# Layer norm, multi-head attention and folded feed-forward, both added to input

A Trainium2 kernel in raw Bass, and a series of changes to it. Each change is traced through the code, then its result is given.

The kernel holds all of `x` in SBUF as `xacc`, normalises it tile by tile, splits the result into fp16 high and low parts, and keeps both the rows (`xn_hi`, `xn_lo`) and their transposes (`xT`) in 24 tile slots. Weights are folded, in part during the first periods of the pipeline described next: query and key into `a_ps`, value and output into `c32`, and both feed-forward matrices into `f32w`. A software pipeline of `PERIODS` steps then runs on PE, ACT, DVE and gpsimd, where each unit covers 128 queries of one head against 1024 keys: scores in six rotating PSUM banks, a maximum per query, exponentials, weighted sums, and adds into `xacc`. There is no automatic scheduling. Order between instructions comes from the engine queues and from counted semaphores, which also guard a DVE read of what an earlier DVE instruction wrote.

## The inputs

The reference program's inputs, by name, type and shape:

~~~text
L0_attn_x: float32 [8, 1024, 128]
L0_attn_proj_q: float32 [8, 128, 128]
L0_attn_proj_k: float32 [128, 128]
L0_attn_proj_v: float32 [128, 128]
L0_attn_proj_o: float32 [8, 128, 128]
L0_ffn_w1: float32 [8, 128, 512]
L0_ffn_w2: float32 [8, 512, 128]
~~~

## The kernel

This version passes the check below.

~~~python
import math
import concourse.bass as bass
from concourse import mybir
from contextlib import ExitStack
F32, F16, U32 = mybir.dt.float32, mybir.dt.float16, mybir.dt.uint32
ALU = mybir.AluOpType
ACT = mybir.ActivationFunctionType
AX_X, AX_XY = mybir.AxisListType.X, mybir.AxisListType.XY
P = 128
EPS = 1e-5
TINY = 2.0 ** -100
EXPONENT = 0x7F800000
LOG_BOOST = math.log(16.0)
def attention_ffn(nc, x, wq, wk, wv, wo, w1, w2, out):
    B, N, D = x.shape
    H = wq.shape[0]
    E, _, M = w1.shape
    assert D == P and N == 1024 and H == 8 and M == 512
    NT = N // P
    HT = NT // 2
    TILES = B * NT
    PAIRS = B * H
    BLOCKS = 2 * PAIRS
    UNITS = 4 * BLOCKS
    PERIODS = UNITS + 9
    MC = M // P
    YW = P + 2
    BANK = 512
    SB = 6
    PR = 4
    RING = 12
    KEEP = 3 * NT
    AHEAD = NT + 2
    FIRST_TILES = ((0, HT), (HT, HT), (NT, AHEAD - NT))
    x_tiles = x.rearrange("b (t p) d -> p (b t) d", p=P)
    out_tiles = out.rearrange("b (t p) d -> p (b t) d", p=P)
    ctx = ExitStack()
    with ctx:
        def sb(name, shape, dt):
            return ctx.enter_context(nc.sbuf_tensor(name, shape, dt))
        def pb(name, shape, dt=F32):
            return ctx.enter_context(nc.psum_tensor(name, shape, dt))
        def sem(name):
            return ctx.enter_context(nc.semaphore(name))
        xacc = sb("xacc", [P, TILES, D], F32)
        xn_hi = sb("xn_hi", [P, KEEP, D], F16)
        xn_lo = sb("xn_lo", [P, KEEP, D], F16)
        xT = sb("xT", [P, 2, KEEP * P], F16)
        xn32 = sb("xn32", [P, AHEAD, D], F32)
        stats = sb("stats", [P, AHEAD + 2, 6], F32)
        mean_var = sb("mean_var", [P, AHEAD + 2, 2], F32)
        var_eps = sb("var_eps", [P, AHEAD + 2], F32)
        rstd = sb("rstd", [P, AHEAD + 2], F32)
        minus_half = sb("minus_half", [P, AHEAD], F32)
        a_hi = sb("a_hi", [P, H, P], F16)
        a_lo = sb("a_lo", [P, H, P], F16)
        c_hi = sb("c_hi", [P, H, YW], F16)
        c_lo = sb("c_lo", [P, H, YW], F16)
        c32 = sb("c32", [P, H * P], F32)
        f32w = sb("f32w", [P, D], F32)
        f_hi = sb("f_hi", [P, D], F16)
        f_lo = sb("f_lo", [P, D], F16)
        amax = sb("amax", [P, 3], F32)
        amax_one = sb("amax_one", [1, 3], F32)
        ones_row = sb("ones_row", [1, P], F32)
        amax_floor = sb("amax_floor", [P, 3], F32)
        scale = sb("scale", [P, 3], F32)
        inv_scale = sb("inv_scale", [P, 3], F32)
        ident = sb("ident", [P, P], F32)
        ident16 = sb("ident16", [P, P], F16)
        centre = sb("centre", [P, P], F32)
        g_hi = sb("g_hi", [P, 2, BANK], F16)
        g_lo = sb("g_lo", [P, 2, BANK], F16)
        key_max = sb("key_max", [P, 2, P], F16)
        minus_max = sb("minus_max", [P, 2, P], F16)
        pr32 = sb("pr32", [P, PR, N], F32)
        pr_hi = sb("pr_hi", [P, RING, N], F16)
        pr_lo = sb("pr_lo", [P, RING, N], F16)
        t_hi = sb("t_hi", [P, BANK], F16)
        t_lo = sb("t_lo", [P, BANK], F16)
        recip = sb("recip", [P, 2, 2], F32)
        y_tmp = sb("y_tmp", [P, 2, 2, D], F32)
        ffn_tmp = sb("ffn_tmp", [P, D], F32)
        w1_sb = sb("w1_sb", [P, E, M], F32)
        w2_sb = sb("w2_sb", [P, E, MC, D], F32)
        w1T = sb("w1T", [P, E, M], F32)
        wkv = sb("wkv", [P, 2, P], F32)
        wkvT = sb("wkvT", [P, 2 * P], F32)
        wq_first = sb("wq_first", [P, H], F32)
        boost = sb("boost", [P, 1], F32)
        wq_sb = pr32[:, 0, :].rearrange("p (h k) -> p h k", h=H)
        wo_sb = pr32[:, 1, :].rearrange("p (h k) -> p h k", h=H)
        wqT = pr32[:, 2, :].rearrange("p (h d) -> p h d", h=H)
        woT = pr32[:, 3, :]
        s_ps = pb("s_ps", [P, SB * BANK])
        t_ps = pb("t_ps", [P, 2 * BANK])
        q_in, o_in, kv_in = sem("q_in"), sem("o_in"), sem("kv_in")
        x_in = [sem("x_in%d" % n) for n in range(5)]
        w1_in, w2_in = sem("w1_in"), sem("w2_in")
        consts, slot_set = sem("consts"), sem("slot_set")
        transposed, evacuated, kv_ready, folded, c_copied = (
            sem(n) for n in ("transposed", "evacuated", "kv_ready", "folded", "c_copied"))
        wq_first_ready = sem("wq_first_ready")
        amax_ready, amax_rowed, amax_found, amax_spread, scales_a, scales, hi_ready, weights_ready = (
            sem(n) for n in ("amax_ready", "amax_rowed", "amax_found", "amax_spread", "scales_a", "scales", "hi_ready",
                             "weights_ready"))
        ln_stats, ln_mean, ln_var, ln_rstd, ln_xn32, ln_hi, xn_ready = (
            sem(n) for n in ("ln_stats", "ln_mean", "ln_var", "ln_rstd", "ln_xn32", "ln_hi", "xn_ready"))
        xT_ps, xT_ready = sem("xT_ps"), sem("xT_ready")
        g_ps, g_hi_ready, g_lo_ready = sem("g_ps"), sem("g_hi_ready"), sem("g_lo_ready")
        high_done, keys_max, turned, max_found, rowed, bias_ready = (
            sem(n) for n in ("high_done", "keys_max", "turned", "max_found", "rowed", "bias_ready"))
        scores_ready, exp_done, p_hi_ready, p_lo_ready = (
            sem(n) for n in ("scores_ready", "exp_done", "p_hi_ready", "p_lo_ready"))
        pv_done, t_hi_ready, t_lo_ready = sem("pv_done"), sem("t_hi_ready"), sem("t_lo_ready")
        y_ps, y_recip, y_scaled, y_added = sem("y_ps"), sem("y_recip"), sem("y_scaled"), sem("y_added")
        ffn_ps, ffn_scaled, ffn_added = sem("ffn_ps"), sem("ffn_scaled"), sem("ffn_added")
        w1_turned, w1_evacuated, f_ps, f_copied = (
            sem(n) for n in ("w1_turned", "w1_evacuated", "f_ps", "f_copied"))
        stored = sem("stored")
        block = ctx.enter_context(nc.Block())
        def x_hi(tile, count=1):
            return xT[:, 0, (tile % KEEP) * P:(tile % KEEP + count) * P]
        def x_lo(tile, count=1):
            return xT[:, 1, (tile % KEEP) * P:(tile % KEEP + count) * P]
        def batch_tile(k):
            return (k // (2 * H)) * NT
        def query_tile(k):
            return batch_tile(k) + (k % 2) * HT
        def head(k):
            return (k // 2) % H
        def bank(u, half):
            at = (2 * u + half) % SB
            return s_ps[:, at * BANK:(at + 1) * BANK]
        def both_banks(u):
            at = (2 * u) % SB
            return s_ps[:, at * BANK:(at + 2) * BANK]
        a_ps = s_ps[:, 4 * BANK:6 * BANK]
        def c_ps(half):
            return s_ps[:, (2 + half) * BANK:(3 + half) * BANK]
        def first_turned(first):
            return (t_ps[:, BANK:2 * BANK] if first == 0 else s_ps[:, 3 * BANK:4 * BANK]).bitcast(F16)
        def summing(n):
            return (n + 1) // 4 - 2
        def sum_bank(k):
            return t_ps[:, (k % 2) * BANK:(k % 2 + 1) * BANK]
        W1_BANK, FOLD_BANK = 0, 1
        FOLDS = {4: 0, 5: 1}
        def turn_bank(n):
            return sum_bank(FOLD_BANK) if n < 4 else sum_bank(summing(n) + 1)
        def maxima_turned(u):
            if u % 4 == 2:
                return bank(u + 1, 1)[:, 0:P // 2].bitcast(F16)
            return turn_bank(u)[:, 0:P // 2].bitcast(F16)
        def maxima_row(u):
            return turn_bank(u + 1)[:, 2 * P:3 * P]
        def ffn_tile(n):
            pair, at = divmod(n, 8)
            late = pair - (PAIRS - NT)
            if at == 4:
                tile = pair - 2 if late < 0 else PAIRS - NT - 1 + 2 * late
            elif at == 0 and late >= 0:
                tile = PAIRS - NT - 2 + 2 * late
            else:
                return None
            return tile if 0 <= tile < TILES else None
        def turn_tile(n):
            pair, at = divmod(n, 8)
            if n == 4:
                return NT
            return pair + NT if at == 0 and pair >= 1 and pair + NT < TILES else None
        def ln_slot(tile):
            return AHEAD + tile % 2
        def ln_tile(pair):
            return pair + AHEAD if 0 <= pair and pair + AHEAD < TILES else None
        def projected(k):
            return bank(4 * (k - 1) + 2, 1) if k >= 1 else sum_bank(0)
        def head_part(k, g):
            return bank(4 * k + 12 + g, 1)
        SPREAD = {5: 1, 9: 2}
        def amax_row(n):
            return bank(0, 0)[0:1, 0:P] if n is None else bank(n + 1, 0)[0:1, 0:P]
        def amax_spread_ps(n):
            return bank(0, 1)[:, 0:1] if n is None else bank(n + 2, 0)[:, 0:1]
        def ffn_part(n):
            return bank(n + 1, 0)[:, 0:D]
        F_CENTRED = 7
        def turned_part(n):
            return bank(n + 1, 0)[:, 0:P].bitcast(F16)
        @block.sync
        def _(sp):
            sp.dma_start(wkv[:, 0, :], wk).then_inc(kv_in, 16)
            sp.dma_start(wkv[:, 1, :], wv).then_inc(kv_in, 16)
            sp.dma_start(xacc[:, 0:HT, :], x_tiles[:, 0:HT, :]).then_inc(x_in[0], 16)
            sp.dma_start(xacc[:, HT:NT, :], x_tiles[:, HT:NT, :]).then_inc(x_in[1], 16)
            sp.dma_start(wo_sb, wo.rearrange("h d v -> d h v")).then_inc(o_in, 16)
            sp.dma_start(xacc[:, NT:AHEAD, :], x_tiles[:, NT:AHEAD, :]).then_inc(x_in[2], 16)
            sp.dma_start(w1_sb[:, :, :], w1.rearrange("e h n -> h e n")).then_inc(w1_in, 16)
            sp.dma_start(xacc[:, AHEAD:2 * NT, :], x_tiles[:, AHEAD:2 * NT, :]).then_inc(x_in[3], 16)
            sp.dma_start(w2_sb[:, :, :, :], w2.rearrange("e (c p) d -> p e c d", p=P)).then_inc(w2_in, 16)
            sp.dma_start(xacc[:, 2 * NT:TILES, :], x_tiles[:, 2 * NT:TILES, :]).then_inc(x_in[4], 16)
            for b in range(B):
                for half in range(2):
                    k = 2 * (b * H + H - 1) + half
                    first = query_tile(k)
                    sp.wait_ge(ffn_added, first + HT)
                    sp.wait_ge(y_added, 2 * k + 2)
                    sp.dma_start(out_tiles[:, first:first + HT, :], xacc[:, first:first + HT, :]).then_inc(stored, 16)
            sp.wait_ge(stored, 16 * 2 * B)
        @block.gpsimd
        def _(pool):
            pool.memset(ident[:, :], 0.0).then_inc(consts, 1)
            pool.memset(minus_half[:, :], -0.5).then_inc(consts, 1)
            pool.wait_ge(consts, 1)
            pool.affine_select(out=ident[:, :], in_=ident[:, :], compare_op=ALU.not_equal, fill=1.0,
                               base=0, pattern=[[-1, P]], channel_multiplier=1).then_inc(consts, 1)
            pool.wait_ge(consts, 3)
            pool.tensor_copy(centre[:, :], ident[:, :]).then_inc(consts, 1)
            pool.wait_ge(consts, 5)
            pool.memset(centre[0:1, :], -1.0).then_inc(consts, 1)
            pool.wait_ge(consts, 6)
            pool.memset(centre[0:1, 0:1], 0.0).then_inc(consts, 1)
            def first_rstd(g):
                first, count = FIRST_TILES[g]
                pool.wait_ge(ln_var, g + 1)
                pool.tensor_tensor(rstd[:, first:first + count], var_eps[:, first:first + count],
                                   minus_half[:, 0:count], ALU.pow).then_inc(ln_rstd, count)
            def xn_low(tile, row, tiles):
                pool.wait_ge(ln_hi, tile + tiles)
                if tile:
                    pool.wait_ge(xn_ready, tile)
                at = tile % KEEP
                pool.tensor_tensor(xn_lo[:, at:at + tiles, 1:D], xn32[:, row:row + tiles, 1:D],
                                   xn_hi[:, at:at + tiles, 1:D], ALU.subtract).then_inc(xn_ready, tiles)
            first_rstd(0)
            first_rstd(1)
            xn_low(0, 0, HT)
            xn_low(HT, HT, HT)
            first_rstd(2)
            def normalise_next(tile):
                pool.wait_ge(ln_rstd, tile + 1)
                pool.wait_ge(ln_hi, tile)
                pool.wait_ge(xn_ready, tile)
                slot = ln_slot(tile)
                pool.tensor_scalar(xn32[:, 0, 1:D], xacc[:, tile, 1:D], mean_var[:, slot, 0:1],
                                   rstd[:, slot:slot + 1], ALU.subtract, ALU.mult).then_inc(ln_xn32, 1)
            def p_low(u):
                pool.wait_ge(p_hi_ready, u + 1)
                pool.tensor_tensor(pr_lo[:, u % RING, :], pr32[:, u % PR, :], pr_hi[:, u % RING, :], ALU.subtract)\
                    .then_inc(p_lo_ready, 1)
            def add_head(k, g, ffn_adds):
                tile = query_tile(k) + 2 * g
                acc = xacc[:, tile:tile + 2, :]
                if ffn_adds >= 1:
                    pool.wait_ge(ffn_added, ffn_adds)
                if k >= 1 or g >= 1:
                    pool.wait_ge(y_added, 2 * k + g)
                pool.wait_ge(y_scaled, 2 * k + g + 1)
                pool.tensor_tensor(acc, acc, y_tmp[:, g, :, :], ALU.add).then_inc(y_added, 1)
            def add_ffn(tile, head_adds):
                acc = xacc[:, tile, :]
                pool.wait_ge(y_added, head_adds)
                pool.wait_ge(ffn_scaled, tile + 1)
                pool.tensor_tensor(acc, acc, ffn_tmp[:, :], ALU.add).then_inc(ffn_added, 1)
            head_adds = ffn_adds = 0
            for n in range(PERIODS + 1):
                k, at = divmod(n, 4)
                if n == 2:
                    xn_low(NT, NT, AHEAD - NT)
                if 1 <= n < UNITS:
                    p_low(n - 1)
                if at == 0 and 0 <= k - 3 < BLOCKS:
                    add_head(k - 3, 0, ffn_adds)
                    head_adds += 1
                if (tile := ffn_tile(n)) is not None:
                    add_ffn(tile, head_adds)
                    ffn_adds += 1
                if at == 1 and 0 <= k - 3 < BLOCKS - 1:
                    add_head(k - 3, 1, ffn_adds)
                    head_adds += 1
                if (tile := ln_tile(n // 8 - 1)) is not None:
                    if n % 8 == 0:
                        slot = ln_slot(tile)
                        pool.wait_ge(ln_var, tile - AHEAD + len(FIRST_TILES) + 1)
                        pool.tensor_tensor(rstd[:, slot:slot + 1], var_eps[:, slot:slot + 1], minus_half[:, 0:1], ALU.pow)\
                            .then_inc(ln_rstd, 1)
                    if n % 8 == 1:
                        normalise_next(tile)
                    if n % 8 == 4:
                        xn_low(tile, 0, 1)
        @block.scalar
        def _(act):
            act.dma_start(wq_sb, wq.rearrange("h d k -> d h k")).then_inc(q_in, 16)
            act.wait_ge(consts, 3)
            act.activation(ident16[:, :], ident[:, :], ACT.Copy).then_inc(consts, 1)
            def split_high(tile, row, tiles):
                act.wait_ge(ln_xn32, tile + tiles)
                if tile > NT:
                    act.wait_ge(ln_hi, tile)
                at = tile % KEEP
                act.activation(xn_hi[:, at:at + tiles, 1:D], xn32[:, row:row + tiles, 1:D], ACT.Copy)\
                   .then_inc(ln_hi, tiles)
            def empty_w1(e):
                act.wait_ge(w1_turned, e + 1)
                act.activation(w1T[:, e, :], sum_bank(W1_BANK), ACT.Copy).then_inc(w1_evacuated, 1)
            def high_of_a(first, count):
                heads = a_ps.rearrange("p (h k) -> p h k", h=H)[:, first:first + count, :]
                act.activation(a_hi[:, first:first + count, :], heads, ACT.Copy, scale=inv_scale[:, 0:1])\
                   .then_inc(hi_ready, 1)
            def empty_c(half):
                act.wait_ge(folded, half + 2)
                act.activation(c32[:, half * BANK:(half + 1) * BANK], c_ps(half), ACT.Copy).then_inc(c_copied, 1)
            split_high(0, 0, HT)
            split_high(HT, HT, HT)
            act.wait_ge(transposed, 3)
            act.activation(woT, s_ps[:, N:2 * N], ACT.Copy).then_inc(evacuated, 1)
            act.wait_ge(scales, 1)
            high_of_a(0, 1)
            def g_high(k):
                act.wait_ge(g_ps, k + 1)
                act.activation(g_hi[:, k % 2, :], projected(k), ACT.Copy).then_inc(g_hi_ready, 1)
            def exponentials(u):
                act.wait_ge(scores_ready, u + 1)
                if u >= PR:
                    act.wait_ge(p_lo_ready, u - PR + 1)
                act.activation(pr32[:, u % PR, :], both_banks(u), ACT.Exp, bias=boost[:, 0:1], scale=scale[:, 0:1])\
                   .then_inc(exp_done, 1)
            def p_high(u):
                act.wait_ge(exp_done, u + 1)
                if u >= RING:
                    act.wait_ge(pv_done, (u - RING) // 4 + 1)
                act.activation(pr_hi[:, u % RING, :], pr32[:, u % PR, :], ACT.Copy).then_inc(p_hi_ready, 1)
            def t_high(k):
                act.wait_ge(pv_done, k + 1)
                if k >= 1:
                    act.wait_ge(y_ps, 2 * k)
                act.activation(t_hi[:, :], sum_bank(k), ACT.Copy).then_inc(t_hi_ready, 1)
            g_high(0)
            empty_c(0)
            high_of_a(1, H - 1)
            empty_c(1)
            for n in range(PERIODS):
                k, at = divmod(n, 4)
                if n < 4:
                    empty_w1(2 * n)
                if at == 1 and k + 1 < BLOCKS:
                    g_high(k + 1)
                if at == 2 and 0 <= k - 2 < BLOCKS:
                    t_high(k - 2)
                if 1 <= n <= UNITS:
                    exponentials(n - 1)
                if at == 2 and 2 <= n <= UNITS + 1:
                    p_high(n - 2)
                if at != 1 and 1 <= n <= UNITS:
                    p_high(n - 1)
                if n % 8 == 4 and (tile := ln_tile(n // 8 - 1)) is not None:
                    split_high(tile, 0, 1)
                if n == 7:
                    act.wait_ge(scales, 2)
                    act.activation(c_hi[:, :, 0:P], c32[:, :].rearrange("p (h k) -> p h k", h=H), ACT.Copy,
                                   scale=inv_scale[:, 1:2]).then_inc(hi_ready, 1)
        @block.tensor
        def _(pe):
            def three_pass(dst, lhs_hi, lhs_lo, rhs_hi, rhs_lo, start=True, stop=True):
                pe.matmul(dst, lhs_hi, rhs_hi, start=start, stop=False)
                pe.matmul(dst, lhs_hi, rhs_lo, start=False, stop=False)
                return pe.matmul(dst, lhs_lo, rhs_hi, start=False, stop=stop)
            def keep_going(count):
                for n in range(count):
                    pe.matmul(sum_bank(0).rearrange("p (n c) -> p n c", c=P), ident16[:, :],
                              ident16[:, :].unsqueeze(1).to_broadcast([P, 4, P]), start=True, stop=True)
            pe.wait_ge(consts, 7)
            keep_going(6)
            pe.wait_ge(kv_in, 32)
            for n in range(2):
                last = pe.matmul(t_ps[:, n * P:(n + 1) * P], wkv[:, n, :], centre[:, :], start=True, stop=True)
            last.then_inc(transposed, 1)
            pe.wait_ge(q_in, 16)
            for h in range(H):
                last = pe.transpose(s_ps[:, h * P:(h + 1) * P], wq_sb[:, h, :], ident[:, :])
            last.then_inc(transposed, 1)
            pe.wait_ge(kv_ready, 1)
            keep_going(5)
            pe.wait_ge(evacuated, 1)
            for h in range(H):
                last = pe.matmul(a_ps[:, h * P:(h + 1) * P], wqT[:, h, :], wkvT[:, 0:P], start=True, stop=True)
            last.then_inc(folded, 1)
            pe.wait_ge(o_in, 16)
            for h in range(H):
                last = pe.transpose(s_ps[:, N + h * P:N + (h + 1) * P], wo_sb[:, h, :], ident[:, :])
            last.then_inc(transposed, 1)
            def fold_c(half):
                pe.wait_ge(evacuated, 2)
                if half == 1:
                    pe.wait_ge(xT_ready, NT)
                pe.matmul(c_ps(half), wkvT[:, P:2 * P], woT[:, half * BANK:(half + 1) * BANK], start=True, stop=True)\
                  .then_inc(folded, 1)
            def turn_tiles(first):
                pe.wait_ge(xn_ready, first + HT)
                if first:
                    pe.wait_ge(evacuated, 2)
                for t in range(first, first + HT):
                    at = (t - first) * 2 * P
                    pe.transpose(first_turned(first)[:, at:at + P], xn_hi[:, t, :], ident16[:, :])
                    last = pe.transpose(first_turned(first)[:, at + P:at + 2 * P], xn_lo[:, t, :], ident16[:, :])
                last.then_inc(xT_ps, 1)
            def row_of_amax(weight, n):
                pe.wait_ge(amax_ready, weight + 1)
                pe.matmul(amax_row(n), amax[:, weight:weight + 1], ident[:, :], start=True, stop=True)\
                  .then_inc(amax_rowed, 1)
            def spread_amax(weight, n):
                pe.wait_ge(amax_found, weight + 1)
                pe.matmul(amax_spread_ps(n), ones_row[0:1, :], amax_one[0:1, weight:weight + 1], start=True, stop=True)\
                  .then_inc(amax_spread, 1)
            def turn_w1(e):
                if e == 0:
                    pe.wait_ge(w1_in, 16)
                    pe.wait_ge(g_lo_ready, 1)
                else:
                    pe.wait_ge(w1_evacuated, e)
                for c in range(MC):
                    last = pe.transpose(sum_bank(W1_BANK)[:, c * P:(c + 1) * P], w1_sb[:, e, c * P:(c + 1) * P], ident[:, :])
                last.then_inc(w1_turned, 1)
            def project(k):
                tile = query_tile(k)
                pe.wait_ge(xT_ready, tile + HT)
                three_pass(projected(k), a_hi[:, head(k), :], a_lo[:, head(k), :], x_hi(tile, HT), x_lo(tile, HT))\
                    .then_inc(g_ps, 1)
            def high_pass(u, half):
                k, j = divmod(u, 4)
                if half == 0:
                    if j == 0:
                        pe.wait_ge(g_hi_ready, k + 1)
                        pe.wait_ge(xT_ready, batch_tile(k) + NT)
                    if (tile := ffn_tile(u - 1)) is not None:
                        pe.wait_ge(ffn_scaled, tile + 1)
                    if (tile := turn_tile(u - 1)) is not None:
                        pe.wait_ge(xT_ready, tile + 1)
                    if u >= 3:
                        pe.wait_ge(exp_done, u - 2)
                    if u == 1:
                        pe.wait_ge(c_copied, 1)
                    if u == F_CENTRED + 1:
                        pe.wait_ge(f_copied, 2)
                    if u - 1 in SPREAD:
                        pe.wait_ge(amax_found, SPREAD[u - 1] + 1)
                    if u - 2 in SPREAD:
                        pe.wait_ge(scales, SPREAD[u - 2] + 1)
                else:
                    if j == 2 and k + 1 < BLOCKS:
                        pe.wait_ge(g_lo_ready, k + 2)
                    if j == 0 and k >= 3:
                        pe.wait_ge(y_scaled, 2 * (k - 3) + 1)
                    if j == 1 and k >= 3:
                        pe.wait_ge(y_scaled, 2 * (k - 3) + 2)
                    if j == 3:
                        pe.wait_ge(max_found, u)
                    if u == 1:
                        pe.wait_ge(c_copied, 2)
                dst = bank(u, half)
                keys = batch_tile(k) + half * HT
                for i in range(HT):
                    last = pe.matmul(dst[:, i * P:(i + 1) * P], x_hi(keys + i), g_hi[:, k % 2, j * P:(j + 1) * P],
                                     start=i == 0, stop=False, skip_group_check=True)
                if half == 1:
                    last.then_inc(high_done, 1)
            def low_passes(u):
                k, j = divmod(u, 4)
                pe.wait_ge(bias_ready, u + 1)
                if j == 0:
                    pe.wait_ge(g_lo_ready, k + 1)
                for t in range(NT):
                    dst = bank(u, t // HT)[:, (t % HT) * P:(t % HT + 1) * P]
                    pe.matmul(dst, x_hi(batch_tile(k) + t), g_lo[:, k % 2, j * P:(j + 1) * P],
                              start=False, stop=False, skip_group_check=True)
                    last = pe.matmul(dst, x_lo(batch_tile(k) + t), g_hi[:, k % 2, j * P:(j + 1) * P],
                                     start=False, stop=True, skip_group_check=True)
                last.then_inc(scores_ready, 1)
            def turn_keys_max(u):
                pe.wait_ge(keys_max, u + 1)
                if u >= 1:
                    pe.wait_ge(bias_ready, u)
                if u == 7:
                    pe.wait_ge(f_copied, 1)
                if u == 4:
                    pe.wait_ge(w1_evacuated, E)
                pe.transpose(maxima_turned(u), key_max[:, u % 2, :], ident16[:, :]).then_inc(turned, 1)
            def max_to_row(u):
                pe.wait_ge(max_found, u + 1)
                if u == 3:
                    pe.wait_ge(w1_evacuated, E)
                if u % 4 == 2 and summing(u) >= 0:
                    pe.wait_ge(t_lo_ready, summing(u) + 1)
                pe.matmul(maxima_row(u), minus_max[:, u % 2, :], ident16[:, :], start=True, stop=True)\
                  .then_inc(rowed, 1)
            def weigh(k, t, first, rest):
                tile = (batch_tile(k) + t) % KEEP
                at = (4 * k) % RING
                p_hi, p_lo = pr_hi[:, at:at + 4, t * P:(t + 1) * P], pr_lo[:, at:at + 4, t * P:(t + 1) * P]
                dst = sum_bank(k).rearrange("p (j c) -> p j c", j=4)
                if first:
                    if t == 0:
                        pe.wait_ge(p_lo_ready, 4 * k + 4)
                        if k >= 2:
                            pe.wait_ge(t_lo_ready, k - 1)
                        pe.wait_ge(bias_ready, min(4 * k + 6, UNITS))
                        if k == 1:
                            pe.wait_ge(f_copied, 1)
                    pe.matmul(dst, xn_hi[:, tile, :], p_hi, start=t == 0, stop=False)
                if rest:
                    pe.matmul(dst, xn_hi[:, tile, :], p_lo, start=False, stop=False)
                    done = pe.matmul(dst, xn_lo[:, tile, :], p_hi, start=False, stop=t == NT - 1)
                    if t == NT - 1:
                        done.then_inc(pv_done, 1)
            def fold_ffn(e):
                if e == 0:
                    pe.wait_ge(w2_in, 16)
                    pe.wait_ge(w1_evacuated, E)
                    pe.wait_ge(max_found, 4)
                    pe.wait_ge(bias_ready, 3)
                for c in range(MC):
                    last = pe.matmul(sum_bank(FOLD_BANK)[:, 0:D], w1T[:, e, c * P:(c + 1) * P], w2_sb[:, e, c, :],
                                     start=e == 0 and c == 0, stop=e == E - 1 and c == MC - 1)
                if e == E - 1:
                    last.then_inc(f_ps, 1)
            def chunk(n, place, first=True, rest=True):
                if n < 4 and rest:
                    turn_w1(2 * n + place)
                if n in FOLDS and rest:
                    for e in range(2):
                        fold_ffn(4 * FOLDS[n] + 2 * place + e)
                k, t = summing(n), 2 * ((n + 1) % 4) + 1 + place
                if t == NT:
                    k, t = k + 1, 0
                if 0 <= k < BLOCKS:
                    weigh(k, t, first, rest)
            def head_out(k, g):
                c_h, c_l = c_hi[:, head(k), :], c_lo[:, head(k), :]
                dst = head_part(k, g)
                for q in range(2):
                    cols = slice((2 * g + q) * P, (2 * g + q + 1) * P)
                    last = three_pass(dst[:, q * 256:q * 256 + YW], t_hi[:, cols], t_lo[:, cols], c_h, c_l)
                last.then_inc(y_ps, 1)
            def small_products(n):
                k, at = divmod(n, 4)
                if 2 <= n <= UNITS + 1:
                    pe.wait_ge(exp_done, n - 1)
                if n == 1:
                    pe.wait_ge(weights_ready, 2)
                if n == F_CENTRED:
                    pe.wait_ge(f_copied, 1)
                    pe.matmul(ffn_part(n), centre[:, :], f32w[:, :], start=True, stop=True).then_inc(f_ps, 1)
                if n in SPREAD:
                    row_of_amax(SPREAD[n], n)
                if n - 1 in SPREAD:
                    spread_amax(SPREAD[n - 1], n - 1)
                if at == 1 and k + 1 < BLOCKS:
                    project(k + 1)
                if at == 3 and 0 <= k - 2 < BLOCKS:
                    if k == 2:
                        pe.wait_ge(weights_ready, 3)
                    pe.wait_ge(t_lo_ready, k - 1)
                    if k >= 3:
                        pe.wait_ge(y_scaled, 2 * (k - 2))
                    head_out(k - 2, 0)
                if (tile := ffn_tile(n)) is not None:
                    pe.wait_ge(weights_ready, 4)
                    three_pass(ffn_part(n), x_hi(tile), x_lo(tile), f_hi[:, :], f_lo[:, :]).then_inc(ffn_ps, 1)
                if (tile := turn_tile(n)) is not None:
                    pe.wait_ge(xn_ready, tile + 1)
                    pe.transpose(turned_part(n)[:, 0:P], xn_hi[:, tile % KEEP, :], ident16[:, :])
                    pe.transpose(turned_part(n)[:, P:2 * P], xn_lo[:, tile % KEEP, :], ident16[:, :]).then_inc(xT_ps, 1)
                if at == 0 and 0 <= k - 3 < BLOCKS:
                    head_out(k - 3, 1)
            keep_going(8)
            row_of_amax(0, None)
            turn_tiles(0)
            spread_amax(0, None)
            keep_going(5)
            pe.wait_ge(weights_ready, 1)
            project(0)
            turn_tiles(HT)
            fold_c(0)
            for n in range(PERIODS):
                at = n % 4
                if n < UNITS:
                    high_pass(n, 0)
                if 1 <= n <= UNITS and at != 3:
                    max_to_row(n - 1)
                if n < UNITS:
                    high_pass(n, 1)
                if 1 <= n <= UNITS and at == 3:
                    max_to_row(n - 1)
                if n == 0:
                    fold_c(1)
                chunk(n, 0)
                small_products(n)
                if 1 <= n <= UNITS:
                    low_passes(n - 1)
                if at == 2:
                    chunk(n, 1, rest=False)
                if n < UNITS:
                    turn_keys_max(n)
                chunk(n, 1, first=at != 2)
        @block.vector
        def _(dve):
            dve.memset(xn_hi[:, :, 0:1], 1.0).then_inc(slot_set, 1)
            dve.memset(xn_lo[:, :, 0:1], 0.0).then_inc(slot_set, 1)
            dve.memset(boost[:, :], LOG_BOOST).then_inc(slot_set, 1)
            dve.memset(c_hi[:, :, P:YW], 0.0).then_inc(slot_set, 1)
            dve.memset(c_lo[:, :, P:YW], 0.0).then_inc(slot_set, 1)
            dve.memset(minus_max[:, :, :], 0.0).then_inc(slot_set, 1)
            dve.wait_ge(slot_set, 6)
            dve.memset(c_hi[0:1, :, P:P + 1], 1.0).then_inc(slot_set, 1)
            dve.memset(ones_row[:, :], 1.0).then_inc(slot_set, 1)
            dve.wait_ge(slot_set, 8)
            def tile_mean(slot):
                dve.bn_aggr(mean_var[:, slot, :], stats[:, slot, :]).then_inc(ln_mean, 1)
            def normalise(tile, slot, row):
                dve.tensor_scalar(xn32[:, row, 1:D], xacc[:, tile, 1:D], mean_var[:, slot, 0:1],
                                  rstd[:, slot:slot + 1], ALU.subtract, ALU.mult).then_inc(ln_xn32, 1)
            def split_high(tile, row, tiles):
                dve.wait_ge(ln_xn32, tile + tiles)
                dve.wait_ge(ln_hi, tile)
                at = tile % KEEP
                dve.tensor_copy(xn_hi[:, at:at + tiles, 1:D], xn32[:, row:row + tiles, 1:D]).then_inc(ln_hi, tiles)
            def find_amax(n, source):
                dve.tensor_reduce(amax[:, n:n + 1], source, AX_X, ALU.max, apply_absolute_value=True)\
                   .then_inc(amax_ready, 1)
            def reduce_amax(weight, n):
                dve.wait_ge(amax_rowed, weight + 1)
                dve.tensor_reduce(amax_one[0:1, weight:weight + 1], amax_row(n), AX_X, ALU.max).then_inc(amax_found, 1)
            def power_of_two(weight, n):
                dve.wait_ge(amax_spread, weight + 1)
                dve.tensor_scalar_max(amax_floor[:, weight:weight + 1], amax_spread_ps(n), TINY).then_inc(scales_a, 1)
                dve.wait_ge(scales_a, 2 * weight + 1)
                dve.tensor_scalar(scale[:, weight:weight + 1].bitcast(U32), amax_floor[:, weight:weight + 1].bitcast(U32),
                                  EXPONENT, None, ALU.bitwise_and).then_inc(scales_a, 1)
                dve.wait_ge(scales_a, 2 * weight + 2)
                dve.reciprocal(inv_scale[:, weight:weight + 1], scale[:, weight:weight + 1]).then_inc(scales, 1)
                dve.wait_ge(scales, weight + 1)
            def low_of_a(first, count):
                heads = a_ps.rearrange("p (h k) -> p h k", h=H)[:, first:first + count, :]
                dve.wait_ge(hi_ready, 1 if first == 0 else 2)
                dve.scalar_tensor_tensor(out=a_lo[:, first:first + count, :], in0=heads, scalar=inv_scale[:, 0:1],
                                         in1=a_hi[:, first:first + count, :], op0=ALU.mult, op1=ALU.subtract)\
                   .then_inc(weights_ready, 1)
            dve.wait_ge(transposed, 1)
            dve.tensor_copy(wkvT[:, :], t_ps[:, 0:2 * P]).then_inc(kv_ready, 1)
            def tile_stats(g):
                first, count = FIRST_TILES[g]
                dve.wait_ge(x_in[g], 16)
                for t in range(first, first + count):
                    dve.bn_stats(stats[:, t, :], xacc[:, t, :]).then_inc(ln_stats, 1)
            def tile_means(g):
                first, count = FIRST_TILES[g]
                for t in range(first, first + count):
                    dve.wait_ge(ln_stats, t + 1)
                    tile_mean(t)
                dve.wait_ge(ln_mean, first + count)
                dve.tensor_scalar_add(var_eps[:, first:first + count], mean_var[:, first:first + count, 1], EPS)\
                   .then_inc(ln_var, 1)
            def normalise_first(g, begin=0, end=HT):
                first, count = FIRST_TILES[g]
                dve.wait_ge(ln_rstd, first + count)
                for t in range(first + begin, first + min(end, count)):
                    normalise(t, t, t)
            def copy_first(first):
                dve.wait_ge(xT_ps, first // HT + 1)
                dve.tensor_copy(xT[:, :, first * P:(first + HT) * P].rearrange("p k (t c) -> p k t c", c=P),
                                first_turned(first).rearrange("p (t k c) -> p k t c", k=2, c=P)).then_inc(xT_ready, HT)
            tile_stats(0)
            wq_turned = s_ps[:, 0:N].rearrange("p (h d) -> p h d", h=H)
            dve.wait_ge(transposed, 2)
            dve.tensor_copy(wq_first[:, :], wq_turned[:, :, 0]).then_inc(wq_first_ready, 1)
            dve.wait_ge(wq_first_ready, 1)
            dve.tensor_tensor(wqT, wq_turned, wq_first[:, :].unsqueeze(2).to_broadcast([P, H, P]), ALU.subtract)\
               .then_inc(evacuated, 1)
            tile_means(0)
            tile_stats(1)
            tile_means(1)
            normalise_first(0)
            dve.wait_ge(folded, 1)
            find_amax(0, a_ps)
            normalise_first(1, 0, 2)
            reduce_amax(0, None)
            normalise_first(1, 2, 4)
            power_of_two(0, None)
            copy_first(0)
            low_of_a(0, 1)
            tile_stats(2)
            tile_means(2)
            copy_first(HT)
            def g_low(k):
                dve.wait_ge(g_hi_ready, k + 1)
                dve.tensor_tensor(g_lo[:, k % 2, :], projected(k), g_hi[:, k % 2, :], ALU.subtract).then_inc(g_lo_ready, 1)
            def max_of_keys(u):
                dve.wait_ge(high_done, u + 1)
                dve.tensor_reduce(key_max[:, u % 2, :], both_banks(u).rearrange("p (t q) -> p q t", q=P),
                                  AX_X, ALU.max).then_inc(keys_max, 1)
            def find_max(u):
                dve.wait_ge(turned, u + 1)
                dve.tensor_reduce(minus_max[:, u % 2, 0:1], maxima_turned(u), AX_X, ALU.max, negate=True)\
                   .then_inc(max_found, 1)
            def place_bias(u):
                k, j = divmod(u, 4)
                dve.wait_ge(rowed, u + 1)
                if j == 0:
                    dve.wait_ge(g_lo_ready, k + 1)
                dve.tensor_copy(g_lo[0:1, k % 2, j * P:(j + 1) * P], maxima_row(u)[0:1, :]).then_inc(bias_ready, 1)
            def p_low_last():
                u = UNITS - 1
                dve.wait_ge(p_hi_ready, u + 1)
                dve.tensor_tensor(pr_lo[:, u % RING, :], pr32[:, u % PR, :], pr_hi[:, u % RING, :], ALU.subtract)\
                   .then_inc(p_lo_ready, 1)
            def t_low(k):
                dve.wait_ge(t_hi_ready, k + 1)
                dve.tensor_tensor(t_lo[:, :], sum_bank(k), t_hi[:, :], ALU.subtract).then_inc(t_lo_ready, 1)
            def scale_head(k, g):
                count = 2 * k + g + 1
                y = head_part(k, g).rearrange("p (q c) -> p q c", c=256)
                dve.wait_ge(y_ps, count)
                dve.reciprocal(recip[:, g, :], y[:, :, P]).then_inc(y_recip, 1)
                if count > 2:
                    dve.wait_ge(y_added, count - 2)
                dve.wait_ge(y_recip, count)
                dve.scalar_tensor_tensor(out=y_tmp[:, g, :, :], in0=y[:, :, 0:D], scalar=scale[:, 1:2],
                                         in1=recip[:, g, :].unsqueeze(2).to_broadcast([P, 2, D]),
                                         op0=ALU.mult, op1=ALU.mult).then_inc(y_scaled, 1)
            def scale_ffn(n, tile):
                dve.wait_ge(ffn_ps, tile + 1)
                if tile >= 1:
                    dve.wait_ge(ffn_added, tile)
                dve.tensor_scalar(ffn_tmp[:, :], ffn_part(n), scale[:, 2:3], None, ALU.mult).then_inc(ffn_scaled, 1)
            def copy_turned(n, tile):
                at = (tile % KEEP) * P
                dve.wait_ge(xT_ps, tile - NT + 3)
                dve.tensor_copy(xT[:, :, at:at + P], turned_part(n)[:, 0:2 * P].rearrange("p (k c) -> p k c", k=2))\
                   .then_inc(xT_ready, 1)
            def between_maxima(n):
                k, at = divmod(n, 4)
                if (tile := ffn_tile(n)) is not None:
                    scale_ffn(n, tile)
                if (tile := turn_tile(n)) is not None:
                    copy_turned(n, tile)
                if at == 0 and 0 <= k - 3 < BLOCKS:
                    scale_head(k - 3, 1)
                if at == 1 and k + 1 < BLOCKS:
                    g_low(k + 1)
                if at == 2 and 0 <= k - 2 < BLOCKS:
                    t_low(k - 2)
                if at == 3 and 0 <= k - 2 < BLOCKS:
                    scale_head(k - 2, 0)
                if n == 0:
                    low_of_a(1, H - 1)
                if n in SPREAD:
                    reduce_amax(SPREAD[n], n)
                if n - 1 in SPREAD:
                    power_of_two(SPREAD[n - 1], n - 1)
                if n == 6:
                    dve.wait_ge(f_ps, 1)
                    dve.tensor_copy(f32w[:, :], sum_bank(FOLD_BANK)[:, 0:D]).then_inc(f_copied, 1)
                if n == F_CENTRED:
                    dve.wait_ge(f_ps, 2)
                    dve.tensor_copy(f32w[:, :], ffn_part(n)).then_inc(f_copied, 1)
                if n == 10:
                    dve.tensor_scalar(f_hi[:, :], f32w[:, :], inv_scale[:, 2:3], None, ALU.mult).then_inc(hi_ready, 1)
            def before_bias(n):
                pair, at = divmod(n, 8)
                if at == 0 and (tile := ln_tile(pair)) is not None:
                    if pair == 0:
                        dve.wait_ge(x_in[3], 16)
                    if tile == 2 * NT:
                        dve.wait_ge(x_in[4], 16)
                    dve.bn_stats(stats[:, ln_slot(tile), :], xacc[:, tile, :]).then_inc(ln_stats, 1)
                if at == 1 and (tile := ln_tile(pair)) is not None:
                    dve.wait_ge(ln_stats, tile + 1)
                    dve.wait_ge(ln_xn32, tile - 1)
                    tile_mean(ln_slot(tile))
                if at == 3 and (tile := ln_tile(pair)) is not None:
                    dve.wait_ge(ln_mean, tile + 1)
                    slot = ln_slot(tile)
                    dve.tensor_scalar_add(var_eps[:, slot:slot + 1], mean_var[:, slot, 1:2], EPS).then_inc(ln_var, 1)
                if n < 4:
                    dve.wait_ge(w1_turned, 2 * n + 2)
                    dve.tensor_copy(w1T[:, 2 * n + 1, :], sum_bank(W1_BANK)).then_inc(w1_evacuated, 1)
                if n == 0:
                    normalise_first(2)
                if n == 1:
                    split_high(NT, NT, AHEAD - NT)
                if n == 4:
                    dve.wait_ge(c_copied, 2)
                    find_amax(1, c32[:, :])
                if n == 8:
                    dve.wait_ge(f_copied, 2)
                    find_amax(2, f32w[:, :])
                if n == 8:
                    dve.wait_ge(hi_ready, 3)
                    dve.scalar_tensor_tensor(out=c_lo[:, :, 0:P], in0=c32[:, :].rearrange("p (h k) -> p h k", h=H),
                                             scalar=inv_scale[:, 1:2], in1=c_hi[:, :, 0:P],
                                             op0=ALU.mult, op1=ALU.subtract).then_inc(weights_ready, 1)
                if n == 11:
                    dve.wait_ge(hi_ready, 4)
                    dve.scalar_tensor_tensor(out=f_lo[:, :], in0=f32w[:, :], scalar=inv_scale[:, 2:3], in1=f_hi[:, :],
                                             op0=ALU.mult, op1=ALU.subtract).then_inc(weights_ready, 1)
            g_low(0)
            for n in range(PERIODS):
                if 1 <= n <= UNITS:
                    place_bias(n - 1)
                if n < UNITS:
                    max_of_keys(n)
                between_maxima(n)
                if n < UNITS:
                    find_max(n)
                before_bias(n)
                if n == UNITS + 1:
                    p_low_last()
            last = query_tile(BLOCKS - 1) + 2
            dve.wait_ge(y_scaled, 2 * BLOCKS)
            dve.wait_ge(ffn_added, TILES)
            dve.wait_ge(y_added, 2 * BLOCKS - 4)
            dve.tensor_tensor(xacc[:, last:last + 2, :], xacc[:, last:last + 2, :], y_tmp[:, 1, :, :], ALU.add)\
               .then_inc(y_added, 1)
_INS = ['L0_attn_x', 'L0_attn_proj_q', 'L0_attn_proj_k', 'L0_attn_proj_v', 'L0_attn_proj_o', 'L0_ffn_w1', 'L0_ffn_w2']
def kernel(**inputs):
    import numpy as _np
    import concourse.bacc as _bacc
    from concourse import mybir as _mybir
    from concourse.bass_utils import run_bass_kernel_spmd as _run
    nc = _bacc.Bacc("TRN2", target_bir_lowering=False, num_devices=1)
    arrays, args = {}, []
    for name in _INS:
        a = _np.ascontiguousarray(inputs[name])
        arrays[f"in_{name}_dram"] = a
        args.append(nc.dram_tensor(f"in_{name}_dram", a.shape, _mybir.dt.from_np(a.dtype), kind="ExternalInput").ap())
    shape = inputs['L0_attn_x'].shape
    args.append(nc.dram_tensor("out_0_dram", shape, _mybir.dt.float32, kind="ExternalOutput").ap())
    attention_ffn(nc, *args)
    r = _run(nc, [arrays], core_ids=[0])
    return r.results[0]["out_0_dram"]
~~~

## The check

Each version is built for the chip and then run in the instruction-level simulator with its race detector on. The run must end, and the outputs must be finite and agree with the reference within bounds. A version can fail by a data race (a PSUM bank conflict among them), a semaphore race, a deadlock, NaN or inf, wrong values, a read of memory that it has not written, or a refusal by the build. The simulator fills memory that was never written with NaN and refuses most reads of bytes that still belong to an earlier tile.

## Change 1, to the kernel above

~~~diff
--- before.py
+++ after.py
@@ -107,6 +107,7 @@
         ln_stats, ln_mean, ln_var, ln_rstd, ln_xn32, ln_hi, xn_ready = (
             sem(n) for n in ("ln_stats", "ln_mean", "ln_var", "ln_rstd", "ln_xn32", "ln_hi", "xn_ready"))
         xT_ps, xT_ready = sem("xT_ps"), sem("xT_ready")
+        xT_in = sem("xT_in")
         g_ps, g_hi_ready, g_lo_ready = sem("g_ps"), sem("g_hi_ready"), sem("g_lo_ready")
         high_done, keys_max, turned, max_found, rowed, bias_ready = (
             sem(n) for n in ("high_done", "keys_max", "turned", "max_found", "rowed", "bias_ready"))
@@ -164,11 +165,8 @@
             else:
                 return None
             return tile if 0 <= tile < TILES else None
-        def turn_tile(n):
-            pair, at = divmod(n, 8)
-            if n == 4:
-                return NT
-            return pair + NT if at == 0 and pair >= 1 and pair + NT < TILES else None
+        def turned_in(tiles):
+            return 32 * (tiles - NT)
         def ln_slot(tile):
             return AHEAD + tile % 2
         def ln_tile(pair):
@@ -185,8 +183,6 @@
         def ffn_part(n):
             return bank(n + 1, 0)[:, 0:D]
         F_CENTRED = 7
-        def turned_part(n):
-            return bank(n + 1, 0)[:, 0:P].bitcast(F16)
         @block.sync
         def _(sp):
             sp.dma_start(wkv[:, 0, :], wk).then_inc(kv_in, 16)
@@ -199,13 +195,33 @@
             sp.dma_start(xacc[:, AHEAD:2 * NT, :], x_tiles[:, AHEAD:2 * NT, :]).then_inc(x_in[3], 16)
             sp.dma_start(w2_sb[:, :, :, :], w2.rearrange("e (c p) d -> p e c d", p=P)).then_inc(w2_in, 16)
             sp.dma_start(xacc[:, 2 * NT:TILES, :], x_tiles[:, 2 * NT:TILES, :]).then_inc(x_in[4], 16)
-            for b in range(B):
-                for half in range(2):
-                    k = 2 * (b * H + H - 1) + half
-                    first = query_tile(k)
-                    sp.wait_ge(ffn_added, first + HT)
-                    sp.wait_ge(y_added, 2 * k + 2)
-                    sp.dma_start(out_tiles[:, first:first + HT, :], xacc[:, first:first + HT, :]).then_inc(stored, 16)
+            def turn(tile):
+                batch = tile // NT
+                at = tile % KEEP
+                sp.wait_ge(xn_ready, tile + 1)
+                if tile > NT:
+                    sp.wait_ge(xT_in, turned_in(tile))
+                if tile >= KEEP:
+                    sp.wait_ge(scores_ready, (batch - 2) * 8 * H)
+                    sp.wait_ge(ffn_ps, tile - KEEP + 1)
+                sp.dma_start(xT[:, 0, at * P:(at + 1) * P], xn_hi[:, at, :], transpose=True).then_inc(xT_in, 16)
+                sp.dma_start(xT[:, 1, at * P:(at + 1) * P], xn_lo[:, at, :], transpose=True).then_inc(xT_in, 16)
+            def store(b, half):
+                k = 2 * (b * H + H - 1) + half
+                first = query_tile(k)
+                sp.wait_ge(ffn_added, first + HT)
+                sp.wait_ge(y_added, 2 * k + 2)
+                sp.dma_start(out_tiles[:, first:first + HT, :], xacc[:, first:first + HT, :]).then_inc(stored, 16)
+            for tile in range(NT, AHEAD):
+                turn(tile)
+            for pair in range(PAIRS):
+                if (tile := ln_tile(pair - 1)) is not None:
+                    turn(tile)
+                if pair >= H + 1 and (pair - H - 1) % H == 0:
+                    for half in range(2):
+                        store((pair - H - 1) // H, half)
+            for half in range(2):
+                store(B - 1, half)
             sp.wait_ge(stored, 16 * 2 * B)
         @block.gpsimd
         def _(pool):
@@ -423,7 +439,10 @@
                 last.then_inc(w1_turned, 1)
             def project(k):
                 tile = query_tile(k)
-                pe.wait_ge(xT_ready, tile + HT)
+                if tile < NT:
+                    pe.wait_ge(xT_ready, tile + HT)
+                else:
+                    pe.wait_ge(xT_in, turned_in(tile + HT))
                 three_pass(projected(k), a_hi[:, head(k), :], a_lo[:, head(k), :], x_hi(tile, HT), x_lo(tile, HT))\
                     .then_inc(g_ps, 1)
             def high_pass(u, half):
@@ -431,11 +450,12 @@
                 if half == 0:
                     if j == 0:
                         pe.wait_ge(g_hi_ready, k + 1)
-                        pe.wait_ge(xT_ready, batch_tile(k) + NT)
+                        if k < 2 * H:
+                            pe.wait_ge(xT_ready, NT)
+                        else:
+                            pe.wait_ge(xT_in, turned_in(batch_tile(k) + NT))
                     if (tile := ffn_tile(u - 1)) is not None:
                         pe.wait_ge(ffn_scaled, tile + 1)
-                    if (tile := turn_tile(u - 1)) is not None:
-                        pe.wait_ge(xT_ready, tile + 1)
                     if u >= 3:
                         pe.wait_ge(exp_done, u - 2)
                     if u == 1:
@@ -566,10 +586,6 @@
                 if (tile := ffn_tile(n)) is not None:
                     pe.wait_ge(weights_ready, 4)
                     three_pass(ffn_part(n), x_hi(tile), x_lo(tile), f_hi[:, :], f_lo[:, :]).then_inc(ffn_ps, 1)
-                if (tile := turn_tile(n)) is not None:
-                    pe.wait_ge(xn_ready, tile + 1)
-                    pe.transpose(turned_part(n)[:, 0:P], xn_hi[:, tile % KEEP, :], ident16[:, :])
-                    pe.transpose(turned_part(n)[:, P:2 * P], xn_lo[:, tile % KEEP, :], ident16[:, :]).then_inc(xT_ps, 1)
                 if at == 0 and 0 <= k - 3 < BLOCKS:
                     head_out(k - 3, 1)
             keep_going(8)
@@ -732,17 +748,10 @@
                 if tile >= 1:
                     dve.wait_ge(ffn_added, tile)
                 dve.tensor_scalar(ffn_tmp[:, :], ffn_part(n), scale[:, 2:3], None, ALU.mult).then_inc(ffn_scaled, 1)
-            def copy_turned(n, tile):
-                at = (tile % KEEP) * P
-                dve.wait_ge(xT_ps, tile - NT + 3)
-                dve.tensor_copy(xT[:, :, at:at + P], turned_part(n)[:, 0:2 * P].rearrange("p (k c) -> p k c", k=2))\
-                   .then_inc(xT_ready, 1)
             def between_maxima(n):
                 k, at = divmod(n, 4)
                 if (tile := ffn_tile(n)) is not None:
                     scale_ffn(n, tile)
-                if (tile := turn_tile(n)) is not None:
-                    copy_turned(n, tile)
                 if at == 0 and 0 <= k - 3 < BLOCKS:
                     scale_head(k - 3, 1)
                 if at == 1 and k + 1 < BLOCKS:
~~~

The change replaces the PE transposes and DVE copies that fill `xT` for tiles from `NT` on with transposing DMAs on the sync queue, counted on `xT_in`. Two things are to be checked: whether the `scores_ready` and `ffn_ps` waits in `turn` put every read of an `xT` slot before its overwrite, and whether the sync queue's order of `turn` and `store` lets every wait be met.

`xT` has `KEEP` = 24 tile slots, so reuse starts at tile 24, over tile - 24 of batch - 3. That slot is read by `project`, `high_pass`, `low_passes` and the feed-forward `three_pass`. A batch has 8 * H = 64 units and `low_passes` adds one each, so `(batch - 2) * 8 * H` means batch - 3's last unit is done. The Trainium skill's TensorE page says matmuls complete in program order, which covers its earlier passes and projections. `ffn_ps` rises in tile order, so `tile - KEEP + 1` covers the remaining reader.

Each tile adds 32 to `xT_in`, and the next is issued only at `turned_in(tile)`, so PE's counts name landed tiles. On the sync queue pass `pair`, from 1 on and while tiles remain, turns tile pair + 9, and `store` of batch b stands behind tile 8b + 18. Its counts are complete on gpsimd by period 64b + 76, while PE first asks for batch b + 2 in period 64b + 125. Batch b + 1 ends at tile 8b + 15, ahead of the store. The reuse waits name work from periods before the tile's own `xn_low`, so no wait needs anything queued behind it.

Verdict: it passes the check.

Result: the version passed the check.

## Change 2, to the kernel above

~~~diff
--- before.py
+++ after.py
@@ -576,11 +576,10 @@
             row_of_amax(0, None)
             turn_tiles(0)
             spread_amax(0, None)
-            keep_going(5)
+            keep_going(6)
             pe.wait_ge(weights_ready, 1)
             project(0)
             turn_tiles(HT)
-            fold_c(0)
             for n in range(PERIODS):
                 at = n % 4
                 if n < UNITS:
@@ -592,6 +591,7 @@
                 if 1 <= n <= UNITS and at == 3:
                     max_to_row(n - 1)
                 if n == 0:
+                    fold_c(0)
                     fold_c(1)
                 chunk(n, 0)
                 small_products(n)
@@ -767,6 +767,9 @@
                     dve.tensor_scalar(f_hi[:, :], f32w[:, :], inv_scale[:, 2:3], None, ALU.mult).then_inc(hi_ready, 1)
             def before_bias(n):
                 pair, at = divmod(n, 8)
+                if n == 0:
+                    tile_stats(2)
+                    tile_means(2)
                 if at == 0 and (tile := ln_tile(pair)) is not None:
                     if pair == 0:
                         dve.wait_ge(x_in[3], 16)
@@ -775,7 +778,8 @@
                     dve.bn_stats(stats[:, ln_slot(tile), :], xacc[:, tile, :]).then_inc(ln_stats, 1)
                 if at == 1 and (tile := ln_tile(pair)) is not None:
                     dve.wait_ge(ln_stats, tile + 1)
-                    dve.wait_ge(ln_xn32, tile - 1)
+                    if tile >= AHEAD + 2:
+                        dve.wait_ge(ln_xn32, tile - 1)
                     tile_mean(ln_slot(tile))
                 if at == 3 and (tile := ln_tile(pair)) is not None:
                     dve.wait_ge(ln_mean, tile + 1)
@@ -784,9 +788,9 @@
                 if n < 4:
                     dve.wait_ge(w1_turned, 2 * n + 2)
                     dve.tensor_copy(w1T[:, 2 * n + 1, :], sum_bank(W1_BANK)).then_inc(w1_evacuated, 1)
-                if n == 0:
+                if n == 1:
                     normalise_first(2)
-                if n == 1:
+                if n == 2:
                     split_high(NT, NT, AHEAD - NT)
                 if n == 4:
                     dve.wait_ge(c_copied, 2)
~~~

The change moves `fold_c(0)` into period 0, lengthens one `keep_going`, adds group 2 statistics to `before_bias`, delays that group's normalisation and limits one `ln_xn32` wait. Two things are to be checked: whether `tile_mean` may write `mean_var` for tiles below `AHEAD + 2` without that wait, and whether each awaited `ln_stats`, `ln_mean` and `ln_var` count stands for the write its waiter needs.

`mean_var` has `AHEAD + 2` = 12 slots. `FIRST_TILES` fills slots 0 to 9, and `ln_slot` gives tiles 10 and 11 the slots 10 and 11, which nothing has read. From tile 12 on the wait stays: `ln_xn32` at tile - 1 includes the tile two earlier, the slot's last user. This place holds. `fold_c(0)` still makes `folded` 2 ahead of `fold_c(1)`.

`tile_stats(2)` and `tile_means(2)` still stand ahead of `copy_first(HT)`, where they bring `ln_stats` to 4 + 4 + 2 = 10. The added pair in period 0 issues two more `bn_stats` into rows 8 and 9 of `stats`, counts 11 and 12. Its `dve.wait_ge(ln_stats, t + 1)` asks for 9 and 10, both already reached. `bn_aggr` then reads row 8 of `stats` with no wait covering the write just issued: a race on `stats`.

The repeat reads unchanged `xacc` rows and writes equal bytes, so a chip would get the right numbers at this read; the detector's rule is what breaks. The surplus also meets tile 10's waits for `ln_stats` 11 and `ln_var` 4 early, but those come later.

Verdict: it fails with a data race.

Result: the version failed with a data race.

~~~text
RaceCondition: Single-core race (core 0)
READ(stats) without proper synchronization with prior op WRITE(stats) which is DVE instruction #55, but this READ is only synchronized with DVE instructions through #52.
Prior Instruction I-30716 : DVE BNStats wait:S[x_in2]>=16 out=[dt.float32@stats_set+48:[[72, 128], [1, 6]]] in=[dt.float32@xacc_set+1024:[[8192, 128], [1, 128]]]  update:S[ln_stats]++1
Current Instruction I-30719 : DVE BNStatsAggregate wait:S[ln_stats]>=9 out=[dt.float32@mean_var_set+16:[[24, 128], [1, 2]]] in=[dt.float32@stats_set+48:[[72, 128], [1, 6]]]  update:S[ln_mean]++1
~~~

## Change 3, to the kernel above

~~~diff
--- before.py
+++ after.py
@@ -107,6 +107,7 @@
         ln_stats, ln_mean, ln_var, ln_rstd, ln_xn32, ln_hi, xn_ready = (
             sem(n) for n in ("ln_stats", "ln_mean", "ln_var", "ln_rstd", "ln_xn32", "ln_hi", "xn_ready"))
         xT_ps, xT_ready = sem("xT_ps"), sem("xT_ready")
+        xT_in = sem("xT_in")
         g_ps, g_hi_ready, g_lo_ready = sem("g_ps"), sem("g_hi_ready"), sem("g_lo_ready")
         high_done, keys_max, turned, max_found, rowed, bias_ready = (
             sem(n) for n in ("high_done", "keys_max", "turned", "max_found", "rowed", "bias_ready"))
@@ -741,8 +742,6 @@
                 k, at = divmod(n, 4)
                 if (tile := ffn_tile(n)) is not None:
                     scale_ffn(n, tile)
-                if (tile := turn_tile(n)) is not None:
-                    copy_turned(n, tile)
                 if at == 0 and 0 <= k - 3 < BLOCKS:
                     scale_head(k - 3, 1)
                 if at == 1 and k + 1 < BLOCKS:
~~~

The change creates a semaphore `xT_in` and removes the call of `copy_turned` from `between_maxima`. Two things are to be checked: whether `xT_ready` still reaches every count that `high_pass` and `project` wait for, and whether the columns of `xT` for tiles from `NT` on are written before `x_hi` and `x_lo` hand them to a matmul.

`xT_ready` is raised by `copy_first`, which adds `HT` = 4 and is called twice, and by `copy_turned`, which adds 1 per tile. Without the latter's call the total stays 8, and `xT_in` has neither increment nor wait. `fold_c(1)`, `project(0)`, `project(1)` and the first `high_pass` ask for 8 or less. In period 5 `high_pass(5, 0)` evaluates `turn_tile(4)`, which still returns `NT` = 8, and `pe.wait_ge(xT_ready, tile + 1)` asks for 9. No instruction is left that adds to it.

PE stops ahead of `max_to_row(4)` and `project(2)`. `rowed` stays 4, so DVE parks in `place_bias(4)`, which needs 5. `g_ps` stays 2, so ACT parks in `g_high(2)`. `p_hi_ready` stays 4, so gpsimd parks in `p_low(4)`, and the sync queue waits for `ffn_added` 4 with 0 there.

At the second place, PE's transposes reach `turned_part`, but `copy_turned` was the only writer of `xT` columns from tile `NT` on. Batch 1 would multiply unwritten columns; the deadlock in period 5 comes long before.

Verdict: it deadlocks.

Result: the version deadlocked.

~~~text
DeadlockException: Deadlock detected!
simulate(): machine quiescent with 12 timeline(s) still parked — deadlock:
  Core 0: PE is stuck at I-7045 (EventSemaphore, just before kernel.py:464): xT_ready (Sem134) is 8 and must be >= 9. Everything found on this core that adds to it has run; DVE I-30705 (TensorCopy, kernel.py:671) is the last in program order.
  Core 0: ACT is stuck at I-2900 (Activation, kernel.py:322): g_ps (Sem136) is 2 and must be >= 3. PE I-7070 (Matmult, kernel.py:368) would add 1, but comes 22 instructions after I-7045, where PE is stuck; 125 more instructions would add to it.
[cut]
~~~
